# A change to a kernel

A Trainium2 kernel in raw Bass for eight cores. Each change is traced through the code before it is run; then its result is given, and at the end why.

## The inputs

From the reference program:

~~~python
kernel_name = 'mk_macaron_d1_jaxref_1024_24bc87'
def setup_inputs(seed: int = 0):
    np.random.seed(seed)
    _w = jnp.asarray
    def _L0_attn_setup():
        import jax, jax.numpy as jnp
        import numpy as np
        NUM_LANDMARKS = 64
        key = jax.random.key(seed)
        ks = jax.random.split(key, 4)
        B, S, D = (4, 4096, 1024)
        init = 0.02
        return {'hidden_states': jax.random.normal(ks[0], (B, S, D), dtype=jnp.float32), 'Wq': jax.random.normal(ks[1], (D, D), dtype=jnp.float32) * init, 'bq': jnp.zeros((D,), dtype=jnp.float32), 'Wk': jax.random.normal(ks[2], (D, D), dtype=jnp.float32) * init, 'bk': jnp.zeros((D,), dtype=jnp.float32), 'Wv': jax.random.normal(ks[3], (D, D), dtype=jnp.float32) * init, 'bv': jnp.zeros((D,), dtype=jnp.float32)}
    _L0_attn_in = _L0_attn_setup()
    def _L0_ffn_setup():
        import jax, jax.numpy as jnp
        import numpy as np
        B, S, D = (4, 512, 1024)
        E, K, H = (64, 8, 256)
        ES, HS = (2, 2048)
        key = jax.random.key(seed)
        ks = jax.random.split(key, 8)
        scale = 0.02
        rn = lambda k, shape, s: jax.random.normal(k, shape, jnp.float32) * s
        return {'x': rn(ks[0], (B, S, D), 1.0), 'router_w': rn(ks[1], (D, E), scale), 'router_b': jnp.zeros((E,), jnp.float32), 'w1': rn(ks[2], (E, D, H), scale), 'b1': jnp.zeros((E, H), jnp.float32), 'w2': rn(ks[3], (E, H, D), scale), 'b2': jnp.zeros((E, D), jnp.float32), 'sw1': rn(ks[4], (ES, D, HS), scale), 'sb1': jnp.zeros((ES, HS), jnp.float32), 'sw2': rn(ks[5], (ES, HS, D), scale), 'sb2': jnp.zeros((ES, D), jnp.float32)}
    _L0_ffn_in = _L0_ffn_setup()
    _d = {
        "L0_attn_hidden_states": _L0_attn_in["hidden_states"],
        "L0_attn_Wq": _L0_attn_in["Wq"],
        "L0_attn_bq": _L0_attn_in["bq"],
        "L0_attn_Wk": _L0_attn_in["Wk"],
        "L0_attn_bk": _L0_attn_in["bk"],
        "L0_attn_Wv": _L0_attn_in["Wv"],
        "L0_attn_bv": _L0_attn_in["bv"],
        "L0_ffn_router_w": _L0_ffn_in["router_w"],
        "L0_ffn_router_b": _L0_ffn_in["router_b"],
        "L0_ffn_w1": _L0_ffn_in["w1"],
        "L0_ffn_b1": _L0_ffn_in["b1"],
        "L0_ffn_w2": _L0_ffn_in["w2"],
        "L0_ffn_b2": _L0_ffn_in["b2"],
        "L0_ffn_sw1": _L0_ffn_in["sw1"],
        "L0_ffn_sb1": _L0_ffn_in["sb1"],
        "L0_ffn_sw2": _L0_ffn_in["sw2"],
        "L0_ffn_sb2": _L0_ffn_in["sb2"],
    }
    _x0 = _d["L0_attn_hidden_states"]
    _d["L0_attn_hidden_states"] = jax.random.normal(jax.random.fold_in(jax.random.key(seed), 1), (8, 2048, 1024), dtype=_x0.dtype)
    del _x0
    return _d
~~~

## The kernel

This version passes the check below. Parts that the changes do not touch are left out, as marked.

~~~python
import numpy as np
import ml_dtypes
import contextlib
import concourse.bass as bass
import concourse.mybir as mybir
from concourse.bass_utils import run_bass_kernel_spmd
F32 = mybir.dt.float32
BF16 = mybir.dt.bfloat16
F16 = mybir.dt.float16
I32 = mybir.dt.int32
U32 = mybir.dt.uint32
AF = mybir.ActivationFunctionType
ALU = mybir.AluOpType
AX = mybir.AxisListType
B, S, D = 8, 2048, 1024
E, TOPK, H = 64, 8, 256
ES, HS = 2, 2048
L = 64
EPS = 1e-5
NST = 3
NT = S // 128
NDK = D // 128
NTL = S * TOPK // 128 + E - 1
NTP = NTL + 1
TILE_OF = [s // NST + (s % NST) * (NTP // NST) for s in range(NTP)]
SKIP = 100000.0
WSO, XGO, XTO, HTO, MO, CWTO = 0, 8192, 14336, 18432, 19456, 21504
SWO, HO, YO, SMO, UBO, ARENA = 25600, 66560, 74752, 87040, 91136, 97280
RTO = 10240
NSW = 4
NCG = 10
CASTS_AFTER = {5: 2, 7: 6, 9: 2, 11: 6, 13: 2, 15: 5}
C_I192, C_I64, C_KV, C_TOKV, C_IOP, C_AP4, C_F32 = 0, 192, 256, 272, 288, 289, 293
C_ID, C_LTRI, C_ONE, C_128, C_SU, C_TU, C_BF = 0, 128, 256, 384, 512, 576, 640
C_IDH, C_I128H, C_I192H, C_ONEH, C_SEL, C_F16 = 0, 128, 256, 448, 576, 960
def sw_place():
    slot, fill, seen = [], [], [0] * NSW
    for gb in range(32):
        s = gb % NSW if gb < 16 else (gb + 2) % NSW
        seen[s] += 1
        slot.append(s)
        fill.append(seen[s])
    return slot, fill
def shared_units(f, c):
    out = []
    for tc in range(4):
        out += [("S1", f, c, tc, hb) for hb in range(8)]
        out += [("S2", f, c, tc, ts, dc) for ts in range(4) for dc in range(2)]
    return out
def frees(u):
    f, c, tc = u[1:4]
    if tc != 3:
        return []
    if u[0] == "S1":
        return [c * 4 + u[4] // 4] if u[4] % 4 == 3 else []
    return [c * 4 + 2, c * 4 + 3] if u[4:] == (3, 1) else []
def make_plan():
    plan = []
    casts = [("CAST", i) for i in range(32)]
    def unit(u):
        plan.append(u)
        for b in frees(u):
            gb = u[1] * 16 + b + NSW
            if gb < 16 * (u[1] + 1):
                plan.append(("SW", gb))
                for _ in range(CASTS_AFTER.get(gb, 0)):
                    plan.append(casts.pop(0))
    def route(f):
        return ([("CNT", f), ("END", f), ("VPOS", f), ("WSEL", f)]
                + [("FIND", f, k) for k in range(TOPK)]
                + [("SLOT", f), ("CWT", f, 0), ("CWT", f, 1)]
                + [("INV", f, t) for t in range(NT)] + [("TIDX", f)])
    def ffn(f):
        ln = 2 * f
        for g in range(4):
            plan.append(("LNS", ln, g))
            plan.extend(("LNA", ln, t) for t in range(4 * g, 4 * g + 4))
            plan.append(("LOG", f, g))
            us = shared_units(f, 0)[16 * g:16 * g + 16]
            for u in us[:8]:
                unit(u)
            plan.append(("TOP", f, g))
            for u in us[8:]:
                unit(u)
        rest = shared_units(f, 1) + shared_units(f, 2)
        per = 2 if f == 0 else 1
        for it in route(f):
            plan.append(it)
            for u in rest[:per]:
                unit(u)
            rest = rest[per:]
        if f == 0:
            for u in rest + shared_units(f, 3):
                unit(u)
            rest = []
        assert not casts
        plan.extend(("UG", f, j) for j in range(3))
        plan.extend(("WG", f, j) for j in range(NST))
        for j in range(2):
            plan.append(("T", f, j))
            plan.append(("UG", f, j + 3))
        n, done = len(rest), 0
        for s in range(NTL):
            plan.append(("M1", f, s))
            if s + 2 < NTL:
                plan.append(("T", f, s + 2))
                if s + 5 < NTL:
                    plan.append(("UG", f, s + 5))
            while done < n * (2 * s + 1) // (2 * NTL):
                unit(rest[done])
                done += 1
            plan.append(("M2", f, s))
            if s + NST < NTL:
                plan.append(("WG", f, s + NST))
            while done < n * (2 * s + 2) // (2 * NTL):
                unit(rest[done])
                done += 1
            if f == 0 and s == NTL // 2:
                plan.append(("WK",))
                plan.append(("WV",))
        last = shared_units(f, 3) if f == 1 else []
        plan.extend(("CG", f, n) for n in range(NCG))
        for u in last[:16]:
            unit(u)
        for g in range(4):
            for u in last[16 * g + 16:16 * g + 32]:
                unit(u)
            for n in range(32 * g, 32 * g + 32):
                plan.append(("COMB", f, n))
                if n + NCG < 128:
                    plan.append(("CG", f, n + NCG))
            if f == 0:
                plan.append(("LNS", 1, g))
                plan.extend(("LNA", 1, t) for t in range(4 * g, 4 * g + 4))
    def attention():
        for t in range(NT + 1):
            if t < NT:
                plan.append(("K", t))
            if t >= 1:
                plan.append(("KL", t - 1))
        plan.append(("WQ",))
        plan.append(("KLE",))
        for t in range(NT + 2):
            if t < NT:
                plan.append(("V", t))
                plan.append(("KT", t))
            if 0 <= t - 1 < NT:
                plan.append(("K2", t - 1))
            if t >= 2:
                plan.append(("MID", t - 2))
        plan.append(("MIDE",))
        plan.extend(("SW", gb) for gb in range(16, 18))
        for t in range(NT + 3):
            if t < NT:
                plan.append(("Q", t))
            if 0 <= t - 1 < NT:
                plan.append(("QT", t - 1))
            if 0 <= t - 2 < NT:
                plan.append(("K1", t - 2))
            if t >= 3:
                plan.append(("O", t - 3))
        plan.extend(("SW", gb) for gb in range(18, 20))
    plan.append(("LOAD",))
    plan.extend(("SW", gb) for gb in range(NSW))
    plan.append(("XIN",))
    plan.extend(casts[:9])
    del casts[:9]
    ffn(0)
    attention()
    ffn(1)
    return plan
def build_nc():
    nc = bass.Bass("TRN2", target_bir_lowering=False)
    stack = contextlib.ExitStack()
    def din(name, shape, dt=F32):
        return nc.dram_tensor(name, list(shape), dt, kind="ExternalInput").ap()
    x_in = din("x", (S, D))
    wqkv = [din(n, (128, NDK * D)) for n in ("wq", "wk", "wv")]
    bqkv_in = din("bqkv", (3, D))
    wr_in = din("wr", (128, NDK * E))
    rb_in = din("rb", (1, E))
    w1_in = din("w1", (E * 128, NDK * H))
    w2_in = din("w2", (E * 128, 2 * D))
    b1_in = din("b1", (E, H))
    b2x_in = din("b2x", (E + ES, D))
    sw_in = din("sw", (16, 128, 4096))
    sb1_in = din("sb1", (128, 32))
    cf32_in = din("cf32", (128, C_F32))
    cbf_in = din("cbf", (128, C_BF), BF16)
    cf16_in = din("cf16", (128, C_F16), F16)
    x_out = nc.dram_tensor("out", [S, D], F32, kind="ExternalOutput").ap()
    wbf = nc.dram_tensor("wbf", [E * 128, NDK * H + 2 * D], BF16, kind="Internal").ap()
    u_dram = nc.dram_tensor("u_dram", [S, D], BF16, kind="Internal").ap()
    y_dram = nc.dram_tensor("y_dram", [NTL * 128, D], F32, kind="Internal").ap()
    def sb(name, shape, dt):
        return stack.enter_context(nc.sbuf_tensor(name, list(shape), dt))
    x_sb = sb("x_sb", (128, NT * D), F32)
    uT = sb("uT", (128, NDK * S), BF16)
    arena = sb("arena", (128, ARENA // 2), BF16)
    cf32 = sb("cf32_sb", (128, C_F32), F32)
    cbf = sb("cbf_sb", (128, C_BF), BF16)
    cf16 = sb("cf16_sb", (128, C_F16), F16)
    wr = sb("wr_sb", (128, NDK * E), BF16)
    rb = sb("rb_sb", (1, E), F16)
    b1 = sb("b1_sb", (E, H), F32)
    b2x = sb("b2x_sb", (E + ES, D), F16)
    sb1 = sb("sb1_sb", (128, 32), F32)
    bqkv = sb("bqkv_sb", (3, D), F16)
    tidx = sb("tidx", (128, NTP), I32)
    widx = sb("widx", (128, NTP), I32)
    b1sel = sb("b1sel", (128, 2 * NTP), F32)
    sidx = sb("sidx", (128, NT * TOPK), I32)
    wts = sb("wts", (128, NT * TOPK), F32)
    st = sb("st", (128, 48), F32)
    mv = sb("mv", (128, 2 * NT), F32)
    rstd = sb("rstd", (128, NT), F32)
    sd = sb("sd", (128, NT), F32)
    nm = sb("nm", (128, NT), F32)
    sme = sb("sme", (128, NT), F32)
    rk = sb("rk", (128, NT), F32)
    rq = sb("rq", (128, NT), F32)
    rc = sb("rc", (128, NT), F32)
    cnt = sb("cnt", (64, 4), F32)
    ge = sb("ge", (64, 16), F32)
    tileb = sb("tileb", (64, 1), BF16)
    tl128 = sb("tl128", (64, 128), BF16)
    def view(off, nbytes, dt=BF16):
        v = arena[:, off // 2:(off + nbytes) // 2]
        return v if dt == BF16 else v.bitcast(dt)
    ws = [view(WSO, 8192), view(SMO, 8192), view(SWO + 32768, 8192)]
    xg = [view(XGO + 2048 * i, 2048) for i in range(3)]
    xgT = [view(XTO + 2048 * i, 2048) for i in range(2)]
    hT = [view(HTO + 512 * i, 512) for i in range(2)]
    M = view(MO, 2048)
    cwT = view(CWTO, 4096, F16)
    swt = [view(SWO + 8192 * i, 8192) for i in range(NSW)]
    hsh = view(HO, 8192)
    yt = [view(YO + 4096 * i, 4096, F32) for i in range(3)]
    ub = [view(UBO + 2048 * i, 2048) for i in range(3)]
    ybk = [view(o + 4096 * i, 4096, F32) for o, n in ((0, 4), (YO, 4), (SWO + 32768, 2)) for i in range(n)]
    ex, exm, oh = (view(YO + 4096 * i, 4096, F32) for i in range(3))
    cwd = view(YO + 8192, 2048, F16)
    slotf, ixf, m8, hif, lof = (view(SMO + 512 * i, 512, F32) for i in range(5))
    ix8 = view(SMO + 512 * 5, 512, U32)
    hii, loi = view(SMO + 512 * 6, 512, I32), view(SMO + 512 * 7, 512, I32)
    ind = view(RTO, 384)
    ind2, oneh, wrow, same = (view(RTO + 384 + 768 * i, 768, F32) for i in range(4))
    Bm = [view(640 * i, 256, F16) for i in range(16)]
    Am = [view(640 * i + 256, 384, F16) for i in range(16)]
    wk_t, wv_t = view(SWO, 16384), view(SWO + 16384, 16384)
    kn = ([view(SWO + 32768 + 2048 * i, 2048, F16) for i in range(4)]
          + [view(HO + 2048 * i, 2048, F16) for i in range(4)]
          + [view(YO + 2048 * i, 2048, F16) for i in range(8)])
    ktq = [view(2048 * i, 2048, F16) for i in range(2)]
    k3 = [view(4096 + 2048 * i, 2048, F16) for i in range(2)]
    qn = [view(XGO + 2048 * i, 2048, F16) for i in range(3)]
    klT = view(XTO, 1024, F16)
    midb = view(XTO + 2048, 2048, F16)
    k1s = [view(HTO + 256 * i, 256, F16) for i in range(2)]
    k2s = [view(HTO + 512 + 128 * i, 128, F16) for i in range(2)]
    apr = [view(MO + 8 * i, 8, F16) for i in range(2)]
    p01 = stack.enter_context(nc.psum_tensor("p01", [128, 1024], F32))
    p23 = stack.enter_context(nc.psum_tensor("p23", [128, 1024], F32))
    p45 = stack.enter_context(nc.psum_tensor("p45", [128, 1024], F32))
    p6 = stack.enter_context(nc.psum_tensor("p6", [128, 512], F32))
    p7 = stack.enter_context(nc.psum_tensor("p7", [128, 512], F32))
    def sem(name):
        return stack.enter_context(nc.semaphore(name))
    d_x = [sem(f"d_x{g}") for g in range(4)]
    d_cst, d_cw = sem("d_cst"), sem("d_cw")
    d_sw = [sem(f"d_sw{i}") for i in range(NSW)]
    d_cast, d_u = sem("d_cast"), [sem(f"d_u{i}") for i in range(3)]
    d_xg = [sem(f"d_xg{i}") for i in range(3)]
    d_w = [sem(f"d_w{i}") for i in range(NST)]
    d_y = [sem(f"d_y{i}") for i in range(3)]
    d_cg = [sem(f"d_cg{k}") for k in range(NCG)]
    d_wk, d_wv, d_wq, d_out = sem("d_wk"), sem("d_wv"), sem("d_wq"), sem("d_out")
    dve_ms = sem("dve_ms")
    pe_tr, act_tr = sem("pe_tr"), sem("act_tr")
    pe_log, pe_cnt, pe_end, pe_v, pe_w, pe_inv = (sem(f"pe_{n}") for n in ("log", "cnt", "end", "v", "w", "inv"))
    pe_s1, pe_s2, pe_m1, pe_m2 = (sem(f"pe_{n}") for n in ("s1", "s2", "m1", "m2"))
    pe_l, pe_kl, pe_k2, pe_mid, pe_k1, pe_o = (sem(f"pe_{n}") for n in ("l", "kl", "k2", "mid", "k1", "o"))
    act_sd, dve_var = sem("act_sd"), sem("dve_var")
    act_e, act_s1, act_h, act_ex = (sem(f"act_{n}") for n in ("e", "s1", "h", "ex"))
    act_kl, act_k2, act_mid, act_k1 = (sem(f"act_{n}") for n in ("kl", "k2", "mid", "k1"))
    v_ = sem("dve_self")
    dve_u, dve_nm, dve_top, dve_cnt, dve_ind, dve_w = (sem(f"dve_{n}") for n in ("u", "nm", "top", "cnt", "ind", "w"))
    dve_cwd, dve_inv, dve_tidx, dve_y, dve_s2 = (sem(f"dve_{n}") for n in ("cwd", "inv", "tidx", "y", "s2"))
    dve_cb, dve_mx, dve_r, dve_k3, dve_o = (sem(f"dve_{n}") for n in ("cb", "mx", "r", "k3", "o"))
    plan = make_plan()
    tr = {}
    for it in plan:
        if it[0] in ("LNA", "T", "KT", "QT", "CWT", "WSEL"):
            tr[it] = len(tr) + 1
    sw_slot, sw_fill = sw_place()
    among = set()
    for f in range(2):
        a, b = plan.index(("M1", f, 0)), plan.index(("M2", f, NTL - 1))
        among |= {it for it in plan[a:b] if it[0] == "S2"}
    s2_before = [sum(1 for it in plan[:plan.index(("M1", f, 0))] if it[0] == "S2") for f in range(2)]
    def bank_s2(it):
        return p45[:, 0:512] if it in among else p45[:, (n2(*it[1:]) % 2) * 512:(n2(*it[1:]) % 2) * 512 + 512]
    def n1(f, c, tc, hb):
        return ((f * 4 + c) * 4 + tc) * 8 + hb + 1
    def n2(f, c, tc, ts, dc):
        return ((f * 4 + c) * 4 + tc) * 8 + ts * 2 + dc + 1
    def xt(t, dc=None):
        return x_sb[:, t * D:(t + 1) * D] if dc is None else x_sb[:, t * D + dc * 512:t * D + dc * 512 + 512]
    def uTt(t, dk):
        return uT[:, dk * S + t * 128:dk * S + t * 128 + 128]
    def r3(ap, b):
        return ap.rearrange("p (a b) -> p a b", b=b)
    def pl(i):
        return p01 if i % 2 == 0 else p23
    with nc.Block() as blk:
        @blk.sync
        def _(e):
            for it in plan:
                k = it[0]
                if k == "LOAD":
                    xs = x_in.rearrange("(t p) d -> p t d", p=128)
                    for g in range(4):
                        e.dma_start(out=r3(x_sb[:, g * 4096:(g + 1) * 4096], D),
                                    in_=xs[:, g * 4:g * 4 + 4, :]).then_inc(d_x[g], 16)
                        if g == 0:
                            for dst, src in ((cbf, cbf_in), (cf16, cf16_in), (cf32, cf32_in), (b1, b1_in), (sb1, sb1_in)):
                                e.dma_start(out=dst[:, :], in_=src).then_inc(d_cst, 16)
                elif k == "LNA" and it[1] != 1:
                    a = it[1] * NT + it[2]
                    e.wait_ge(dve_u, a + 1)
                    e.dma_start(out=u_dram[it[2] * 128:it[2] * 128 + 128, :], in_=ub[a % 3]).then_inc(d_u[a % 3], 16)
                elif k == "M2":
                    n = it[1] * NTL + it[2]
                    e.wait_ge(dve_y, 2 * n + 2)
                    r = TILE_OF[it[2]] * 128
                    e.dma_start(out=y_dram[r:r + 128, :], in_=yt[n % 3]).then_inc(d_y[n % 3], 16)
                elif k == "COMB" and it[1] == 1 and it[2] % TOPK == TOPK - 1:
                    t = it[2] // TOPK
                    e.wait_ge(dve_cb, 128 + t * 8 + 8)
                    e.dma_start(out=x_out[t * 128:t * 128 + 128, :], in_=xt(t)).then_inc(d_out, 16)
            e.wait_ge(d_out, 16 * NT)
        @blk.gpsimd
        def _(e):
            top_u, top_w, top_y = e.to_reg(S - 1), e.to_reg(E * 128 - 1), e.to_reg(NTL * 128 - 1)
            for it in plan:
                k = it[0]
                if k == "LOAD":
                    for dst, src in ((wr, wr_in), (rb, rb_in), (b2x, b2x_in), (bqkv, bqkv_in)):
                        e.dma_start(out=dst[:, :], in_=src).then_inc(d_cw, 16)
                elif k == "SW":
                    gb = it[1]
                    f, b = gb // 16, gb % 16
                    if b >= NSW:
                        pb = b - NSW
                        if pb % 4 < 2:
                            e.wait_ge(pe_s1, n1(f, pb // 4, 3, 3 + 4 * (pb % 4)))
                        else:
                            e.wait_ge(pe_s2, n2(f, pb // 4, 3, 3, 1))
                    elif f == 1:
                        e.wait_ge(pe_mid, NT)
                        if b >= 2:
                            e.wait_ge(pe_l, 3 * NT)
                    s = sw_slot[gb]
                    e.dma_start(out=r3(swt[s], 1024), in_=r3(sw_in[b, :, :], 1024)).then_inc(d_sw[s], 16)
                elif k == "XIN":
                    for g in range(4):
                        e.wait_ge(d_x[g], 16)
                elif k == "CAST":
                    r, h = (it[1] // 2) * 512, it[1] % 2
                    e.dma_start(out=wbf[r:r + 512, h * 2048:h * 2048 + 2048],
                                in_=(w2_in if h else w1_in)[r:r + 512, :]).then_inc(d_cast, 16)
                elif k == "UG":
                    f, j = it[1:]
                    n = f * NTL + j
                    if j == 0:
                        e.wait_ge(dve_tidx, f + 1)
                        e.wait_ge(dve_ms, 4)
                        for i in range(3):
                            e.wait_ge(d_u[i], 16 * sum(1 for a in range(2 * NT * f, 2 * NT * f + NT) if a % 3 == i)
                                      + (16 * sum(1 for a in range(NT) if a % 3 == i) if f else 0))
                    if j >= 3:
                        e.wait_ge(pe_tr, tr["T", f, j - 3])
                    e.indirect_dma_start(out=xg[n % 3], out_offset=None, in_=u_dram,
                                         in_offset=bass.IndirectOffsetOnAxis(ap=tidx[:, j:j + 1].bitcast(U32), axis=0),
                                         bounds_check=top_u, oob_is_err=False).then_inc(d_xg[n % 3], 16)
                elif k == "WG":
                    f, j = it[1:]
                    n = f * NTL + j
                    if j == 0:
                        e.wait_ge(dve_w, f + 1)
                        e.wait_ge(pe_inv, NT * (f + 1))
                        e.wait_ge(d_cast, 16 * 32)
                    if j >= NST:
                        e.wait_ge(pe_m2, 2 * (n - NST + 1))
                    e.indirect_dma_start(out=ws[j % NST], out_offset=None, in_=wbf,
                                         in_offset=bass.IndirectOffsetOnAxis(ap=widx[:, j:j + 1].bitcast(U32), axis=0),
                                         bounds_check=top_w, oob_is_err=False).then_inc(d_w[j % NST], 16)
                elif k == "CG":
                    f, c = it[1:]
                    if c == 0:
                        e.wait_ge(pe_m2, 2 * NTL * (f + 1))
                        for i in range(3):
                            e.wait_ge(d_y[i], 16 * sum(1 for n in range(NTL * (f + 1)) if n % 3 == i))
                    if c >= NCG:
                        e.wait_ge(dve_cb, f * 128 + c - NCG + 1)
                    e.indirect_dma_start(out=ybk[c % NCG], out_offset=None, in_=y_dram,
                                         in_offset=bass.IndirectOffsetOnAxis(ap=sidx[:, c:c + 1].bitcast(U32), axis=0),
                                         bounds_check=top_y, oob_is_err=False).then_inc(d_cg[c % NCG], 16)
                elif k == "WK":
                    e.wait_ge(pe_s1, n1(0, 3, 3, 7))
                    e.dma_start(out=r3(wk_t, D), in_=r3(wqkv[1], D)).then_inc(d_wk, 16)
                elif k == "WV":
                    e.wait_ge(pe_s2, n2(0, 3, 3, 3, 1))
                    e.dma_start(out=r3(wv_t, D), in_=r3(wqkv[2], D)).then_inc(d_wv, 16)
                elif k == "WQ":
                    e.wait_ge(pe_l, NT)
                    e.dma_start(out=r3(wk_t, D), in_=r3(wqkv[0], D)).then_inc(d_wq, 16)
        @blk.tensor
        def _(e):
            ident, ltri, ones = cbf[:, C_ID:C_ID + 128], cbf[:, C_LTRI:C_LTRI + 128], cbf[:, C_ONE:C_ONE + 128]
            identh = cf16[:, C_IDH:C_IDH + 128]
            su, tu = cbf[0:64, C_SU:C_SU + 64], cbf[0:64, C_TU:C_TU + 64]
            v128 = cbf[0:64, C_128:C_128 + 128]
            one1 = cf16[0:1, C_ONEH:C_ONEH + 128]
            p6b, p6h = p6[:, :].bitcast(BF16), p6[:, :].bitcast(F16)
            e.wait_ge(d_cst, 16 * 5)
            e.wait_ge(d_cw, 16 * 4)
            def mm(out, lhsT, rhs, start, stop):
                return e.matmul(out=out, lhsT=lhsT, rhs=rhs, start=start, stop=stop, skip_group_check=True)
            def proj(t, w, i, which):
                for dk in range(NDK):
                    for h in range(2):
                        mm(pl(i)[:, h * 512:h * 512 + 512], uTt(t, dk), w[:, dk * D + h * 512:dk * D + h * 512 + 512],
                           dk == 0, False)
                sel = cf16[0:3, C_SEL + 128 * which:C_SEL + 128 * which + 128]
                for h in range(2):
                    ins = mm(pl(i)[:, h * 512:h * 512 + 512], sel, bqkv[:, h * 512:h * 512 + 512], False, True)
                return ins
            def transposes(src, dst, idn, n):
                for dk in range(8):
                    ins = e.transpose(out=dst[:, dk * 128:dk * 128 + 128], in_=src[:, dk * n:dk * n + n], identity=idn)
                return ins
            for it in plan:
                k = it[0]
                if k in ("LNA", "T", "KT", "QT", "CWT", "WSEL") and tr[it] > 1:
                    e.wait_ge(act_tr, tr[it] - 1)
                if k == "LNA":
                    a = it[1] * NT + it[2]
                    e.wait_ge(dve_u, a + 1)
                    transposes(ub[a % 3], p6b, ident, 128).then_inc(pe_tr, 1)
                elif k == "LOG":
                    f, g = it[1:]
                    e.wait_ge(act_tr, tr["LNA", 2 * f, 4 * g + 3])
                    if f * 4 + g > 0:
                        e.wait_ge(act_e, f * 4 + g)
                    for t in range(4 * g, 4 * g + 4):
                        o = p7[:, (t % 4) * 64:(t % 4) * 64 + 64]
                        for dk in range(NDK):
                            mm(o, uTt(t, dk), wr[:, dk * 64:dk * 64 + 64], dk == 0, False)
                        ins = mm(o, one1, rb[:, :], False, True)
                    ins.then_inc(pe_log, 1)
                elif k == "CNT":
                    f = it[1]
                    e.wait_ge(dve_top, 4 * f + 4)
# ... lines 465 to 511 left out
                elif k == "S2":
                    f, c, tc, ts, dc = it[1:]
                    n = n2(f, c, tc, ts, dc)
                    e.wait_ge(act_s1, n1(f, c, tc, 7))
                    if n > 2:
                        e.wait_ge(dve_s2, n - 1 if it in among or c == 3 and tc == 0 else n - 2)
                    o = bank_s2(it)
                    if c == 3:
# ... lines 520 to 523 left out
                    for hk in range(8):
# ... lines 525 to 527 left out
                        ins = mm(o, hsh[:, hk * 512 + ts * 128:hk * 512 + ts * 128 + 128],
                                 swt[sw_slot[gb]][:, (hk % 4) * D + dc * 512:(hk % 4) * D + dc * 512 + 512],
                                 hk == 0 and c != 3, hk == 7)
                    ins.then_inc(pe_s2, 1)
                elif k == "T":
                    f, j = it[1:]
                    n = f * NTL + j
                    e.wait_ge(d_xg[n % 3], 16 * (n // 3 + 1))
                    transposes(xg[n % 3], p6b, ident, 128).then_inc(pe_tr, 1)
                elif k == "M1":
                    f, j = it[1:]
                    n = f * NTL + j
                    e.wait_ge(act_tr, tr["T", f, j])
                    e.wait_ge(d_w[j % NST], 16 * (j // NST + 1 + f * ((NTL + NST - 1 - j % NST) // NST)))
                    if j == 0:
                        e.wait_ge(dve_s2, s2_before[f])
                    for hk in range(2):
                        if n > 0:
                            e.wait_ge(act_h, 2 * (n - 1) + hk + 1)
                        o = p45[:, 512:640] if hk else p7[:, 0:128]
                        for dk in range(NDK):
                            ins = mm(o, ws[j % NST][:, dk * H + hk * 128:dk * H + hk * 128 + 128],
                                     xgT[n % 2][:, dk * 128:dk * 128 + 128], dk == 0, dk == NDK - 1)
                        ins.then_inc(pe_m1, 1)
                elif k == "M2":
                    f, j = it[1:]
                    n = f * NTL + j
                    for hk in range(2):
                        e.wait_ge(act_h, 2 * n + hk + 1)
# ... lines 557 to 563 left out
                elif k == "K":
# ... lines 565 to 568 left out
                    if t >= 2:
                        e.wait_ge(act_ex, t - 1)
                    proj(t, wk_t, t, 1).then_inc(pe_l, 1)
                elif k == "KL":
                    t = it[1]
                    e.wait_ge(dve_r, t + 1)
                    for dk in range(NDK):
                        ins = mm(p7[:, dk * 64 + 4 * t:dk * 64 + 4 * t + 4], kn[t][:, dk * 128:dk * 128 + 128], apr[t % 2], True, True)
                    ins.then_inc(pe_kl, 1)
                elif k == "V":
# ... lines 579 to 581 left out
                    if t < 2:
                        e.wait_ge(act_ex, 15 + t)
                    else:
                        e.wait_ge(dve_k3, t - 1)
                    proj(t, wv_t, t, 2).then_inc(pe_l, 1)
                elif k == "KT":
                    transposes(kn[it[1]], p6h, identh, 128).then_inc(pe_tr, 1)
                elif k == "K2":
                    t = it[1]
# ... lines 591 to 594 left out
                    for dk in range(NDK):
                        ins = mm(p7[:, 0:64], ktq[t % 2][:, dk * 128:dk * 128 + 128], klT[:, dk * 64:dk * 64 + 64], dk == 0, dk == NDK - 1)
                    ins.then_inc(pe_k2, 1)
                elif k == "MID":
# ... lines 599 to 601 left out
                    for h in range(2):
                        ins = mm(p45[0:64, h * 512:h * 512 + 512], k2s[t % 2], k3[t % 2][:, h * 512:h * 512 + 512], t == 0, t == NT - 1)
                    ins.then_inc(pe_mid, 1)
                elif k == "Q":
# ... lines 606 to 608 left out
                    if t < 2:
                        e.wait_ge(dve_k3, 15 + t)
                    else:
                        e.wait_ge(act_ex, NT + t - 1)
                    proj(t, wk_t, t, 0).then_inc(pe_l, 1)
                elif k == "QT":
                    t = it[1]
                    e.wait_ge(act_ex, NT + t + 1)
                    transposes(qn[t % 3], p6h, identh, 128).then_inc(pe_tr, 1)
                elif k == "K1":
                    t = it[1]
                    e.wait_ge(act_tr, tr["QT", t])
                    if t == 0:
                        e.wait_ge(act_k2, NT)
                    else:
                        e.wait_ge(act_k1, t)
                    for dk in range(NDK):
                        ins = mm(p7[0:64, 0:128], klT[:, dk * 64:dk * 64 + 64], ktq[t % 2][:, dk * 128:dk * 128 + 128], dk == 0, dk == NDK - 1)
                    ins.then_inc(pe_k1, 1)
                elif k == "O":
                    t = it[1]
                    e.wait_ge(act_k1, t + 1)
                    if t == 0:
                        e.wait_ge(act_mid, 1)
                    else:
                        e.wait_ge(dve_o, t)
                    for h in range(2):
                        ins = mm(p45[:, h * 512:h * 512 + 512], k1s[t % 2][0:64, :], midb[0:64, h * 512:h * 512 + 512], True, True)
                    ins.then_inc(pe_o, 1)
        @blk.scalar
        def _(e):
            p6b, p6h = p6[:, :].bitcast(BF16), p6[:, :].bitcast(F16)
            e.wait_ge(d_cst, 16 * 5)
            for it in plan:
# ... lines 643 to 671 left out
                elif k == "T":
                    f, j = it[1:]
                    n = f * NTL + j
                    if j >= 2:
                        e.wait_ge(pe_m1, 2 * (n - 1))
                    e.copy(out=xgT[n % 2], in_=p6b).then_inc(act_tr, 1)
                elif k == "M1":
                    f, j = it[1:]
                    n = f * NTL + j
                    if j >= 2:
                        e.wait_ge(pe_m2, 2 * (n - 1))
                    for hk in range(2):
                        e.wait_ge(pe_m1, 2 * n + hk + 1)
                        e.activation(out=hT[n % 2][:, hk * 128:hk * 128 + 128], in_=p45[:, 512:640] if hk else p7[:, 0:128],
                                     func=AF.Silu, bias=b1sel[:, hk * NTP + j:hk * NTP + j + 1], scale=1.0).then_inc(act_h, 1)
                elif k == "K":
                    t = it[1]
                    e.wait_ge(dve_mx, t + 1)
                    e.activation(out=kn[t], in_=pl(t)[:, :], func=AF.Exp, bias=nm[:, t:t + 1], scale=1.0,
                                 accum_out=sme[:, t:t + 1]).then_inc(act_ex, 1)
                elif k == "KLE":
                    e.wait_ge(pe_kl, NT)
                    e.activation(out=klT, in_=p7[:, :], func=AF.Copy, bias=0.0, scale=1.0 / 32.0).then_inc(act_kl, 1)
                elif k == "KT":
                    t = it[1]
                    if t >= 2:
                        e.wait_ge(pe_k2, t - 1)
                    e.copy(out=ktq[t % 2], in_=p6h).then_inc(act_tr, 1)
                elif k == "K2":
                    t = it[1]
# ... lines 702 to 705 left out
                elif k == "MIDE":
                    e.wait_ge(pe_mid, NT)
                    e.copy(out=midb[0:64, :], in_=p45[0:64, :]).then_inc(act_mid, 1)
                elif k == "Q":
                    t = it[1]
                    e.wait_ge(dve_mx, NT + t + 1)
                    if t >= 3:
                        e.wait_ge(pe_tr, tr["QT", t - 3])
                    e.activation(out=qn[t % 3], in_=pl(t)[:, :], func=AF.Exp, bias=nm[:, t:t + 1], scale=1.0,
                                 accum_out=sme[:, t:t + 1]).then_inc(act_ex, 1)
                elif k == "QT":
                    t = it[1]
                    if t >= 2:
                        e.wait_ge(pe_k1, t - 1)
                    e.copy(out=ktq[t % 2], in_=p6h).then_inc(act_tr, 1)
                elif k == "K1":
                    t = it[1]
# ... lines 723 to 727 left out
        def _(e):
# ... lines 729 to 732 left out
            for it in plan:
                k = it[0]
                if k == "LOAD":
                    e.memset(view(0, 14336), 0.0).then_inc(dve_ms, 1)
                    e.memset(view(SMO, 8192), 0.0).then_inc(dve_ms, 1)
                    e.memset(view(SWO + 32768, 8192), 0.0).then_inc(dve_ms, 1)
                    e.memset(cwT[64:66, :], 1.0).then_inc(dve_ms, 1)
                    e.wait_ge(dve_ms, 4)
                elif k == "LNS":
# ... lines 742 to 744 left out
                    elif ln == 1:
                        e.wait_ge(dve_cb, 32 * g + 32)
                    else:
                        e.wait_ge(dve_o, 4 * g + 4)
                    for t in range(4 * g, 4 * g + 4):
# ... lines 750 to 890 left out
                elif k == "S2":
                    f, c, tc, ts, dc = it[1:]
                    n = n2(f, c, tc, ts, dc)
                    e.wait_ge(pe_s2, n)
                    if c > 0:
                        e.wait_ge(dve_s2, n - 32)
                    x = xt(tc * 4 + ts, dc)
                    e.scalar_tensor_tensor(out=x, in0=bank_s2(it), scalar=0.5, in1=x,
                                           op0=ALU.mult, op1=ALU.add).then_inc(dve_s2, 1)
                elif k == "M2":
                    f, j = it[1:]
                    n = f * NTL + j
                    if n >= 3:
                        e.wait_ge(d_y[n % 3], 16 * (n // 3))
# ... lines 905 to 907 left out
                elif k == "COMB":
                    f, c = it[1:]
                    t, n = c // TOPK, f * 128 + c
                    if c % TOPK == 0:
                        e.wait_ge(dve_s2, n2(f, 3, t // 4, t % 4, 1))
                    else:
                        e.wait_ge(dve_cb, n)
                    e.wait_ge(d_cg[c % NCG], 16 * (c // NCG + 1 + f * ((128 + NCG - 1 - c % NCG) // NCG)))
                    e.scalar_tensor_tensor(out=xt(t), in0=ybk[c % NCG], scalar=wts[:, c:c + 1], in1=xt(t),
                                           op0=ALU.mult, op1=ALU.add).then_inc(dve_cb, 1)
                elif k == "K" or k == "Q":
                    t = it[1]
                    i = t if k == "K" else NT + t
                    e.wait_ge(pe_l, t + 1 if k == "K" else 2 * NT + t + 1)
                    e.tensor_reduce(out=nm[:, t:t + 1], in_=pl(t)[:, :], axis=AX.X, op=ALU.max, negate=True).then_inc(dve_mx, 1)
                    if t > 0:
                        e.wait_ge(act_ex, i)
                        r = rk if k == "K" else rq
                        e.reciprocal(out=r[:, t - 1:t], in_=sme[:, t - 1:t]).then_inc(v_, 1)
                        own += 1
                        if k == "K":
                            e.wait_ge(v_, own)
                            if t >= 3:
                                e.wait_ge(pe_kl, t - 2)
                            e.tensor_scalar(out=apr[(t - 1) % 2], in0=cf32[:, C_AP4:C_AP4 + 4], scalar1=rk[:, t - 1:t],
                                            scalar2=None, op0=ALU.mult).then_inc(dve_r, 1)
                    if t == NT - 1:
                        e.wait_ge(act_ex, i + 1)
                        e.reciprocal(out=(rk if k == "K" else rq)[:, t:t + 1], in_=sme[:, t:t + 1]).then_inc(v_, 1)
                        own += 1
                        if k == "K":
                            e.wait_ge(v_, own)
                            e.wait_ge(pe_kl, t - 1)
                            e.tensor_scalar(out=apr[t % 2], in0=cf32[:, C_AP4:C_AP4 + 4], scalar1=rk[:, t:t + 1], scalar2=None,
                                            op0=ALU.mult).then_inc(dve_r, 1)
                elif k == "V":
                    t = it[1]
                    e.wait_ge(pe_l, NT + t + 1)
                    if t >= 2:
                        e.wait_ge(pe_mid, t - 1)
                    e.scalar_tensor_tensor(out=k3[t % 2], in0=kn[t], scalar=rk[:, t:t + 1], in1=pl(t)[:, :], op0=ALU.mult,
                                           op1=ALU.mult).then_inc(dve_k3, 1)
                elif k == "O":
# ... lines 951 to 957 left out
_NC_CACHE = None
# ... lines 959 to 983 left out
def kernel(L0_attn_hidden_states, L0_attn_Wq, L0_attn_bq, L0_attn_Wk, L0_attn_bk,
# ... lines 985 to 988 left out
    if _NC_CACHE is None:
        _NC_CACHE = build_nc()
    nc = _NC_CACHE
    def f32(a):
        return np.ascontiguousarray(np.asarray(a, dtype=np.float32))
    def rows(w):
        return f32(f32(w).reshape(NDK, 128, -1).transpose(1, 0, 2).reshape(128, -1))
# ... lines 996 to 1019 left out
~~~

## The check

Each version is built for the chip and then run in the instruction-level simulator with its race detector on. The run must end, and the outputs must be finite and agree with the reference within bounds. A version can fail by a data race, a semaphore race, a deadlock, NaN or inf, wrong values, a read of memory that it has not written, or a refusal by the build. The simulator fills memory that was never written with NaN and refuses most reads of bytes that still belong to an earlier tile.

## Change 1, to the kernel above

~~~diff
--- before.py
+++ after.py
@@ -28,7 +28,7 @@
 SWO, HO, YO, SMO, UBO, ARENA = 25600, 66560, 74752, 87040, 91136, 97280
 RTO = 10240
 NSW = 4
-NCG = 10
+NCG = 8
 CASTS_AFTER = {5: 2, 7: 6, 9: 2, 11: 6, 13: 2, 15: 5}
 C_I192, C_I64, C_KV, C_TOKV, C_IOP, C_AP4, C_F32 = 0, 192, 256, 272, 288, 289, 293
 C_ID, C_LTRI, C_ONE, C_128, C_SU, C_TU, C_BF = 0, 128, 256, 384, 512, 576, 640
@@ -83,14 +83,15 @@
             for u in us[8:]:
                 unit(u)
         rest = shared_units(f, 1) + shared_units(f, 2)
-        per = 2 if f == 0 else 1
+        per = 2
         for it in route(f):
             plan.append(it)
             for u in rest[:per]:
                 unit(u)
             rest = rest[per:]
+        rest = rest + shared_units(f, 3)
         if f == 0:
-            for u in rest + shared_units(f, 3):
+            for u in rest:
                 unit(u)
             rest = []
         assert not casts
@@ -117,14 +118,8 @@
                 done += 1
             if f == 0 and s == NTL // 2:
                 plan.append(("WK",))
-                plan.append(("WV",))
-        last = shared_units(f, 3) if f == 1 else []
         plan.extend(("CG", f, n) for n in range(NCG))
-        for u in last[:16]:
-            unit(u)
         for g in range(4):
-            for u in last[16 * g + 16:16 * g + 32]:
-                unit(u)
             for n in range(32 * g, 32 * g + 32):
                 plan.append(("COMB", f, n))
                 if n + NCG < 128:
@@ -132,12 +127,14 @@
             if f == 0:
                 plan.append(("LNS", 1, g))
                 plan.extend(("LNA", 1, t) for t in range(4 * g, 4 * g + 4))
+                if g == 3:
+                    plan.append(("WV",))
+                for t in range(4 * g, 4 * g + 4):
+                    plan.append(("K", t))
+                    if t > 0:
+                        plan.append(("KL", t - 1))
     def attention():
-        for t in range(NT + 1):
-            if t < NT:
-                plan.append(("K", t))
-            if t >= 1:
-                plan.append(("KL", t - 1))
+        plan.append(("KL", NT - 1))
         plan.append(("WQ",))
         plan.append(("KLE",))
         for t in range(NT + 2):
@@ -237,7 +234,7 @@
     hsh = view(HO, 8192)
     yt = [view(YO + 4096 * i, 4096, F32) for i in range(3)]
     ub = [view(UBO + 2048 * i, 2048) for i in range(3)]
-    ybk = [view(o + 4096 * i, 4096, F32) for o, n in ((0, 4), (YO, 4), (SWO + 32768, 2)) for i in range(n)]
+    ybk = [view(o + 4096 * i, 4096, F32) for o, n in ((0, 4), (YO, 4)) for i in range(n)]
     ex, exm, oh = (view(YO + 4096 * i, 4096, F32) for i in range(3))
     cwd = view(YO + 8192, 2048, F16)
     slotf, ixf, m8, hif, lof = (view(SMO + 512 * i, 512, F32) for i in range(5))
@@ -247,18 +244,16 @@
     ind2, oneh, wrow, same = (view(RTO + 384 + 768 * i, 768, F32) for i in range(4))
     Bm = [view(640 * i, 256, F16) for i in range(16)]
     Am = [view(640 * i + 256, 384, F16) for i in range(16)]
-    wk_t, wv_t = view(SWO, 16384), view(SWO + 16384, 16384)
-    kn = ([view(SWO + 32768 + 2048 * i, 2048, F16) for i in range(4)]
-          + [view(HO + 2048 * i, 2048, F16) for i in range(4)]
-          + [view(YO + 2048 * i, 2048, F16) for i in range(8)])
-    ktq = [view(2048 * i, 2048, F16) for i in range(2)]
-    k3 = [view(4096 + 2048 * i, 2048, F16) for i in range(2)]
-    qn = [view(XGO + 2048 * i, 2048, F16) for i in range(3)]
-    klT = view(XTO, 1024, F16)
-    midb = view(XTO + 2048, 2048, F16)
+    wk_t, wv_t = view(SWO, 16384), view(WSO, 16384)
+    kn = [view(o + 2048 * i, 2048, F16) for o, n in ((HO, 4), (SWO + 16384, 8), (SWO + 32768, 4)) for i in range(n)]
+    ktq = [view(YO + 2048 * i, 2048, F16) for i in range(2)]
+    k3 = [view(YO + 4096 + 2048 * i, 2048, F16) for i in range(2)]
+    qn = [view(YO + 8192 + 2048 * i, 2048, F16) for i in range(3)]
+    klT = view(XTO + 2048, 1024, F16)
+    midb = view(MO, 2048, F16)
     k1s = [view(HTO + 256 * i, 256, F16) for i in range(2)]
     k2s = [view(HTO + 512 + 128 * i, 128, F16) for i in range(2)]
-    apr = [view(MO + 8 * i, 8, F16) for i in range(2)]
+    apr = [view(HTO + 768 + 8 * i, 8, F16) for i in range(2)]
     p01 = stack.enter_context(nc.psum_tensor("p01", [128, 1024], F32))
     p23 = stack.enter_context(nc.psum_tensor("p23", [128, 1024], F32))
     p45 = stack.enter_context(nc.psum_tensor("p45", [128, 1024], F32))
@@ -410,7 +405,7 @@
                     e.wait_ge(pe_s1, n1(0, 3, 3, 7))
                     e.dma_start(out=r3(wk_t, D), in_=r3(wqkv[1], D)).then_inc(d_wk, 16)
                 elif k == "WV":
-                    e.wait_ge(pe_s2, n2(0, 3, 3, 3, 1))
+                    e.wait_ge(dve_cb, 128)
                     e.dma_start(out=r3(wv_t, D), in_=r3(wqkv[2], D)).then_inc(d_wv, 16)
                 elif k == "WQ":
                     e.wait_ge(pe_l, NT)
~~~

### Trace

1. The hunks, in order.
   - `NCG` 10 to 8: gathers in flight, the `d_cg` and `ybk` indices.
   - `ffn`: `per` is 2 for both layers. The c=3 shared units join `rest`, so in f=1 they run inside the expert loop. `last` goes.
   - `("WV",)` moves after `LNA 1` of g=3. `K`/`KL` are interleaved with COMB in f=0. `attention` keeps only `KL 15`.
   - `ybk` loses its two slots at `SWO + 32768`.
   - Arena views move: `wv_t`, `kn`, `ktq`, `k3`, `qn`, `klT`, `midb`, `apr`.
   - The WV wait becomes `dve_cb` 128.

2. `NCG` = 8. `ybk` has 4 + 4 slots, bytes 0–16384 and 74752–91136. CG c=8 waits `dve_cb >= f*128 + 1`, so COMB 0 has released slot 0. For f=1, c=0, COMB waits 16*(0+1+(128+7)//8) = 16*17. Layer 0 put 16 fills in each slot, so the 17th is right.

3. New layout in bytes.
   - `wk_t` 25600–41984, `wv_t` 0–16384, `klT` 16384–17408, `k1s` 18432–18944, `k2s` 18944–19200, `apr` 19200–19216, `midb` 19456–21504.
   - `kn`: 0–3 at 66560–74752, 4–11 at 41984–58368, 12–15 at 58368–66560.
   - `ktq` 74752–78848, `k3` to 82944, `qn` to 89088.
   - These do not overlap each other, and `kn` now misses every `ybk` slot, as interleaving with COMB needs.

4. Can `kn` overwrite live data? `kn[0..3]` lies over `hsh`, 4–11 over `swt[2]` and `swt[3]`, 12–15 over `ws[2]`. ACT writes `kn[t]` after `dve_mx`, which follows `pe_l` from a K projection that PE issues after every f=0 S2 and M2. The Trainium skill states that MATMULs start and complete in program order, so those reads are finished.

5. Can layer 1's SW loads hit `kn`? gb=16 goes to slot (16+2)%4 = 2 and gb=17 to slot 3, both over `kn[4..11]`. They wait `pe_mid >= NT`. MID t needs `k3`, made by DVE from `kn[t]`, and PE's KT reads precede it. All `kn` reads are over. gb=18 and 19 take `wk_t`, behind `pe_l >= 3 * NT`.

6. WV writes 0–16384, over `ybk[0..3]`, `ws[0]`, `xg` and `xgT[0]`. `dve_cb` 128 ends every COMB read; the queue's earlier CG wait `pe_m2 >= 2*NTL` ends the PE reads. Later `xg` rows that a gather skips contain finite bf16 weights or routing scratch. No NaN source is seen there.

7. `ktq`, `k3` and `qn` lie over `ybk[4..7]`. Their first writes follow PE's V, whose weight load itself waits for all COMB. Layer 1's TOP scratch in the same bytes is written by DVE after O, whose PE work follows all QT and K1. Order holds.

8. K interleaved: K 0–3 follow LNA(1,0..3), then KL 0–2; the next group has K 4, KL 3. DVE at K 4 makes `apr` for t=3 and raises `dve_r` to 4, which KL 3 awaits. K 15 makes both 14 and 15, so `KL 15` in attention has `dve_r` 16. LNA uses p6, K uses p01/p23, and KL uses p7; no LOG is planned for layer norm 1, so p7 keeps its columns until KLE. `nm[:, t]` is rewritten only after u of tile t reached PE. The lines at PE's K that wait for `uT` are left out; a wait for all LNA would block, but nothing printed shows that.

9. The f=1 schedule. Route has 4+8+1+2+16+1 = 32 items, so 64 units go there, and `rest` is 128−64+64 = 128 units. The target before M2 s is 128*(2s+1)//382, and after it 128*(2s+2)//382.
   - s=0: 0, then 0. s=95: 128*191//382 = 64, then 64.
   - s=189: 128*379//382 = 126, then 128*380//382 = 127.
   - s=190: 128*381//382 = 127, then 128.
   - The plan's end is therefore M2 189, S2(1,3,3,3,0), M1 190, M2 190, S2(1,3,3,3,1).

10. Which bank do these last units use? `among |= {it for it in plan[a:b] if it[0] == "S2"}` with `b` at M2 190 excludes the last unit. n2(1,3,3,3,1) = 31*8+8 = 256. As it is not in `among`, `bank_s2` gives 256%2 = 0, `p45[:, 0:512]`. Unit 255 is in `among`, so it also gets `p45[:, 0:512]`. Both share one bank.

11. Does PE wait for DVE's read of unit 255 before writing unit 256? `e.wait_ge(dve_s2, n - 1 if it in among or c == 3 and tc == 0 else n - 2)`: unit 256 is outside `among`, c=3 but tc=3, so the wait is 254. That covers DVE's read of unit 254, not of 255. The other printed wait is `act_s1` for n1(1,3,3,7), which comes before both units.

12. Could something between close it? M1 190 waits `act_tr`, `d_w` and `act_h`, all unrelated to DVE's S2. M2 190 waits `act_h`; its output wait is left out. The most it can need from DVE is `dve_y` through tile 189, and DVE runs M2 189 before S2 255. So even that strongest wait does not cover the read.

13. Was the same tail present before? There `rest` had 96 units and the last, n2(1,2,3,3,1), also fell after M2 190 with wait n−2. But 96*379//382 = 95, so its predecessor stood before M2 189. A `dve_y` wait on tile 189 would then cover DVE's earlier read. At 128 units 380 is needed, which puts the predecessor after M2 189; that cover is lost. The clause `c == 3 and tc == 0` protected the first units after the loop, and now those units lie inside it.

14. Consequence: PE's first matmul of unit 256 starts a fresh group on bank 4 while DVE's `scalar_tensor_tensor` may still be reading unit 255 there. The skill's PSUM page says simultaneous access by two engines to one bank and quadrant is a collision that hardware does not arbitrate. Nothing printed orders the pair.

15. Remaining places. COMB of f=1 begins after every S2 on DVE's queue, with its `dve_s2` wait. The c=3 SW loads follow their freeing units. These close.

16. Weighing: the layout and K interleave trace cleanly apart from the unseen K wait. The final S2 pair in layer 1 has an unordered PE write against a DVE read in p45. The forecast is a data race found there.

Verdict before the run: it fails with a data race (chance of passing: 10 in 100).

### Result

The version failed with a data race.

~~~text
PsumBankConflict: PSUM bank conflict (core 0): PE WRITE(p45) and the earlier DVE READ(p45) both use PSUM bank 4, partitions 0-31, and nothing orders them: the earlier instruction is DVE instruction #2205 and engine PE is only synchronized with DVE instructions through #2204.
Prior Instruction I-35270 : DVE TensorScalarPtr out=[dt.float32@x_sb_set+15360:[[16384, 128], [1, 512]]] in=[dt.float32@p45_set:[[1024, 128], [1, 512]], 0.5, dt.float32@x_sb_set+15360:[[16384, 128], [1, 512]]] op0=AluOpType.mult reverse0=False op1=AluOpType.add reverse1=False apply_transpose=False is_tensor_scalar_addr=False is_scalar_tensor_tensor=True is_tensor_tensor_scan=False negate_second_output=False  update:S[dve_s2]++1
Current Instruction I-26763 :  PE Matmult out=[dt.float32@p45_set:[[1024, 128], [1, 512]]] in=[dt.float16@b2x_sb_set+512:[[1024, 66], [1, 512]], dt.float16@arena_set+12672:[[48640, 66], [1, 128]]] start_tensor_calc=True stop_tensor_calc=False tile_size=(128, 128) tile_position=(0, 0) 
~~~

## Trying a fix

Steps 10–13 found it: `x_sb_set+15360` in DVE #2205 is unit 255, `b2x_sb_set+512` marks PE's unit 256. Both use p45 bank 4, synchronized only through #2204. Extending `among` to `("CG", f, 0)` supplies the n − 1 wait and keeps PE and DVE agreed on the bank.

~~~diff
--- before.py
+++ after.py
@@ -291,5 +291,5 @@
     among = set()
     for f in range(2):
-        a, b = plan.index(("M1", f, 0)), plan.index(("M2", f, NTL - 1))
+        a, b = plan.index(("M1", f, 0)), plan.index(("CG", f, 0))
         among |= {it for it in plan[a:b] if it[0] == "S2"}
     s2_before = [sum(1 for it in plan[:plan.index(("M1", f, 0))] if it[0] == "S2") for f in range(2)]
~~~

Unit 256 joins `among`, keeps `p45[:, 0:512]` and waits for `dve_s2` 255. DVE raises that count before its M2 190, so no cycle arises. Layer 0 has no S2 in the widened slice. No space or total changes. What remains unseen is the last combine with eight gather slots and the final values; the slot counts and waits agree on recounting, so a pass is likely. Chance of passing: 88 in 100.

The patched version passed the check.

The run confirms that the one changed line clears the fault and that no second one shows in the simulator; the patched version was not run on a chip. It cures the fault: PE now waits for the count of unit 255 before it writes unit 256. Both share one bank, so the order is needed, and only that one overlap is given up. The eight gather slots and the earlier K projections stay. The printed lines show no other place to mend.

## Why change 1 failed

The code decides this: a unit whose predecessor used the same half of p45 must wait for `n - 1`, unless another wait, such as M2's on `dve_y`, already covers DVE's read of that predecessor. Membership of `among` gives both that bank and that wait, while `n - 2` by itself is enough only where banks alternate. Before the change, the left-out M2 wait likely protected the last unit, because its predecessor, unit 223, stood before M2 189. On a chip the result could be wrong (not run): the Trainium skill's PSUM page says such a collision is not arbitrated and that colliding reads mostly return wrong data.

The trace in hindsight. The verdict before the run was right. Steps 9 to 12 decided it: the unit counts, the end of `among`, the shared bank and the wait of 254.

Step 8 gives the order loosely: the plan puts each KL t-1 directly after K t (K 0, K 1, KL 0, K 2, KL 1, K 3, KL 2), not KL 0–2 after all four K; its `dve_r` account holds either way. Step 8 left PE's K wait for `uT` open; the patched version keeps the new schedule and passes, so in the simulator that wait does not block. Steps 7 and 8 also leaned on left-out lines (PE's wait for the V weights, one of the writers of `nm`), and step 13's account of the earlier cover on the left-out M2 wait. No second fault was named, and the passing run shows none.

To carry over. When work moves into or out of a loop whose membership picks the PSUM bank and the wait, recompute which units fall at both ends of that set, and check that each unit waits for the previous reader of the bank it really uses.
